# A change to a kernel

A Trainium2 kernel in raw Bass. Each change is traced through the code before it is run; then its result is given, and at the end why.

## The inputs

From the reference program:

~~~python
kernel_name = 'mk_gnn_resnorm_d4_gnn_r32_6e6a53'
~~~

The reference program's inputs, by name, type and shape:

~~~text
x: float32 [3125, 16]
src: int32 [103125]
dst: int32 [103125]
edge_attr_16: float32 [103125, 16]
edge_attr_8: float32 [103125, 8]
edge_type_230: int32 [103125]
edge_type_8: int32 [103125]
node_vec1: float32 [3125, 1]
L1_gnn_W1: float32 [8, 16, 32]
L1_gnn_root1: float32 [16, 32]
L1_gnn_b1: float32 [32]
L1_gnn_W2: float32 [8, 32, 16]
L1_gnn_root2: float32 [32, 16]
L1_gnn_b2: float32 [16]
L2_gnn_rel_weight: float32 [230, 16, 16]
L2_gnn_loop_weight: float32 [16, 16]
L2_gnn_rel_emb: float32 [230, 16]
L3_gnn_W_msg_tp: float32 [16, 8, 16]
L3_gnn_W_msg_lin: float32 [16, 16]
L3_gnn_W_upd_tp: float32 [16, 16, 16]
L3_gnn_W_upd_lin: float32 [16, 16]
~~~

## The kernel

This version passes the check below. Parts that the changes do not touch are left out, as marked.

~~~python
from contextlib import ExitStack
import concourse.bass as bass
from concourse import mybir
F32 = mybir.dt.float32
BF16 = mybir.dt.bfloat16
I32 = mybir.dt.int32
ALU = mybir.AluOpType
ACT = mybir.ActivationFunctionType
AX_X = mybir.AxisListType.X
RMAX = bass.bass_isa.ReduceOp.max
P = 128
N_NODES = 3125
N_EDGES = 103125
NW = -(-N_NODES // P)
T = -(-N_EDGES // P)
G = 13
NG = T // G
assert T % G == 0 and NG % 2 == 0
ON_CHIP = {"l1a": 7}
MAX_ON = max(ON_CHIP.values())
RUN = 3
RUNS = -(-G // RUN)
D = 16
R1 = 8
H1 = 32
R2 = 230
A8 = 8
BANK = 512
WIDE = NW * R1 * D
BN = P // R1
NB = P * NW // BN
BW = P // BN
F = D + 1
BANK_B = BANK // F - 1
BANKS_B = -(-NB // BANK_B)
SUMS_B = BANKS_B * BANK_B
# ... lines 37 to 39 left out
F0 = D + R1
BANK_B0 = BANK // F0 - 1
BANKS_B0 = -(-NB0 // BANK_B0)
assert NB0 % BANKS_B0 == 0 and NB0 // BANKS_B0 == BANK_B0
NB_HALF = NB // 2
SHIFT0 = P - BN0
SHIFT = P - BN
MOVE = SUMS_B * F
WIN_B = 8
GF = WIN_B * F
SUMS = NB + WIN_B
NEAR = G * 2 * F
CHUNKS = 4
WPC = 7
XW = WPC * D
SLOTS = [(0, 4), (4, 7)]
KEY0 = 2 * P
TAB = R2 * D
CH = (TAB + D) // 8
LAST_TAB = TAB - 7 * CH
K1 = D + 1
KX = 3 * K1
KS = 2 * KX
C = 0.01
EPS = 1e-6
MIN_NORM = 1e-10
BALL_EPS = 1e-5
LN_EPS = 1e-5
MAXN = (1.0 - BALL_EPS) / 0.1
SMALL_ATANH = 0.2
SUB = [(0, 7), (7, G)]
NHALF = 2 * NG
SUB_MAX = 7
# ... lines 73 to 75 left out
ZWIN = 49
ZROUND = 28
WIN64 = 64
PB = 100
NBT = BLK8 // PB
LD = LO8 * D
def build(nc, x, dst, src, src_flat, dst_flat, first_flat, tile_first, attr16, attr8, rel230, rel8, w1, root1, b1, w2,
          root2, b2, relw, loopw, relemb, wz, lin_diag, upd_diag, ulin_diag, out):
    x_table = nc.dram_tensor("x_table", [P * NW, D], F32, kind="Internal").ap()
    y_table = nc.dram_tensor("y_table", [P * NW * R1, D], F32, kind="Internal").ap()
    t_table = nc.dram_tensor("t_table", [P * NW * R2, D], F32, kind="Internal").ap()
    z_nodes = nc.dram_tensor("z_nodes", [P * NW, D], F32, kind="Internal").ap()
    near_rows = nc.dram_tensor("near_rows", [P, T], BF16, kind="Internal").ap()
    window_rows = nc.dram_tensor("window_rows", [P, T], BF16, kind="Internal").ap()
    inv_table = nc.dram_tensor("inv_table", [P * NW, R1], F32, kind="Internal").ap()
    lane_rows = nc.dram_tensor("lane_rows", [P, T], BF16, kind="Internal").ap()
    ctx = ExitStack()
    with ctx:
        def sb(name, shape, dt=F32):
            return ctx.enter_context(nc.sbuf_tensor(name, shape, dt))
        def sem(name):
            return ctx.enter_context(nc.semaphore(name))
        edge_keys = sb("edge_keys", [P, 6 * T])
        rel_f, rel230_f, dst_key, dst_blk, dst_key0, dst_blk0 = [edge_keys[:, i * T:(i + 1) * T] for i in range(6)]
# ... lines 100 to 116 left out
        hot_lane = sb("hot_lane", [P, 2, G, P])
# ... lines 118 to 124 left out
        count = sb("count", [P, 2 * P])
# ... lines 126 to 129 left out
        zeros = sb("zeros", [P, BANK])
# ... lines 131 to 145 left out
        node_work = sb("node_work", [P, 5 * NW * D + NW * F])
# ... lines 147 to 158 left out
        acc = ctx.enter_context(nc.psum_tensor("acc", [P, 7 * BANK], F32))
        misc = ctx.enter_context(nc.psum_tensor("misc", [P, BANK], F32))
# ... lines 161 to 208 left out
        hot8 = [hot_small[:, s * SUB_MAX * LO8:(s + 1) * SUB_MAX * LO8] for s in range(2)]
        own = 3 * (TAB + D) // 2
        hot_T, lane_row, chosen = [], [], []
        for s in range(2):
            hot_T.append([big[:, own + c * MAX_ON * P // 2:own + (c + 1) * MAX_ON * P // 2].bitcast(BF16) for c in range(CHUNKS)])
            own += CHUNKS * MAX_ON * P // 2
            lane_row.append(big[:, own:own + MAX_ON * P // 2].bitcast(BF16))
            own += MAX_ON * P // 2
            chosen.append(big[:, own:own + 4 * XW])
            own += 4 * XW
        x_part = [big[:, own + i * CHUNKS * XW // 2:own + (i + 1) * CHUNKS * XW // 2].bitcast(BF16) for i in range(3)]
        own += 3 * CHUNKS * XW // 2
        x_rest = big[:, own:own + CHUNKS * XW]
        own += CHUNKS * XW
        assert own <= T * D
        acc_g = [acc[:, s * BANK:s * BANK + GF] for s in range(2)]
        hot_flat = hot_lane[:, :, :, :].rearrange("p s k e -> p (s k e)")
        flat_i = hot_flat[:, 0:T].bitcast(I32)
        flat_b = hot_flat[:, T:T + T // 2].bitcast(BF16)
        own_flat = 2 * T
        dst_flat_i = hot_flat[:, own_flat:own_flat + T].bitcast(I32)
        first_flat_i = big[:, 0:T].bitcast(I32)
        near_b = rows[:, :, :, :].rearrange("p s k d -> p (s k d)")[:, 0:T // 2].bitcast(BF16)
        window_b = msg[:, :, :, :].rearrange("p s k d -> p (s k d)")[:, 0:T // 2].bitcast(BF16)
        near_row = [hot_flat[:, s * G * P:s * G * P + G * P // 2].bitcast(BF16) for s in range(2)]
        window_row = [hot_flat[:, s * G * P + G * P // 2:(s + 1) * G * P].bitcast(BF16) for s in range(2)]
        int_a = moving[:, 0, 0:T].bitcast(I32)
        int_b = moving[:, 0, T:2 * T].bitcast(I32)
        int_c = moving[:, 0, 2 * T:3 * T].bitcast(I32)
        int_d = moving[:, 0, 3 * T:4 * T].bitcast(I32)
        int_e = moving[:, 1, 0:T].bitcast(I32)
# ... lines 240 to 256 left out
        s_posed = sem("node_product_ready")
        s_tangent = sem("tangent_transposed")
        s_wsplit = sem("weight_parts_ready")
        s_wstack = sem("weight_parts_stacked")
        s_table = sem("table_source_ready")
        s_written = sem("table_written")
        s_index = sem("gather_rows_ready")
        s_landed = {ph: [sem(f"rows_landed_{ph}_{s}") for s in range(2)] for ph in ("l1a", "l1b", "l2", "l3")}
        PH = ("l0", "l1a", "l1b", "l2", "l3")
        s_ready = {ph: sem(f"messages_ready_{ph}") for ph in PH}
        s_used = {ph: sem(f"messages_used_{ph}") for ph in PH}
        s_wready = {ph: sem(f"wide_ready_{ph}") for ph in PH}
        s_wused = {ph: sem(f"wide_used_{ph}") for ph in PH}
        s_step = {ph: sem(f"message_step_{ph}") for ph in PH}
        s_summed = sem("sums_complete")
        s_summed3 = sem("sums_by_source_complete")
        s_widesum = sem("wide_sums_out")
        s_evac = {ph: sem(f"group_sums_added_{ph}") for ph in ("l1a", "l1b", "l2")}
        s_sumread = sem("sums_read")
        s_norm = sem("squared_norms_ready")
        s_tanh = sem("tanh_ready")
        s_stat = sem("table_operand_ready")
        s_tabps = sem("table_product_ready")
        s_ev_a = sem("table_evacuated_by_scalar")
        s_ev_v = sem("table_evacuated_by_vector")
        s_tabst = [sem(f"table_stored_{s}") for s in range(2)]
        s_nrow = [sem(f"dst_rows_loaded_{s}") for s in range(2)]
        s_wrow = [sem(f"window_rows_loaded_{s}") for s in range(2)]
        s_hotdst = sem("dst_one_hot_ready")
        s_zps = sem("z_product_ready")
        s_zhigh = sem("z_high_ready")
# ... lines 288 to 321 left out
        def upper(ap):
            return ap.bitcast(BF16).rearrange("p (n two) -> p n two", two=2)[:, :, 1]
        def pairs(eng, body, peel=2, tail=0):
            for g in range(peel):
                body(g, g % 2, g // 2)
            with eng.Fori(peel // 2, (NG - tail) // 2) as i:
                body(2 * i, 0, i)
                body(2 * i + 1, 1, i)
            for g in range(NG - tail, NG):
                body(g, g % 2, g // 2)
        def windows(eng, body):
            body(0, 0, 0)
            body(1, 1, 0)
            with eng.Fori(1, NW // 2) as i:
                body(2 * i, 0, i)
                body(2 * i + 1, 1, i)
            body(NW - 1, 0, NW // 2)
        def later(g):
            return not isinstance(g, int) or g >= 2
        def not_first(g):
            return not isinstance(g, int) or g >= 1
        def has_next(g, n=1):
            return not isinstance(g, int) or g + n < NG
        def at(g):
            return bass.ds(g * G, G)
        COLUMNS = {"l1a": D, "l1b": D, "l2": F}
        totals_b = sums_b[:, 0:NB, 0:D]
        def rel_ps(r):
            return misc[:, 0:NW * D] if r == R1 - 1 else acc[:, r * BANK:r * BANK + NW * D]
        def near(s):
            return moving_flat[:, s * NEAR:(s + 1) * NEAR].rearrange("p (k b f) -> p k b f", b=2, f=F)
        def near0(s):
            return moving[:, s, 0:G * 2 * F0].rearrange("p (k b f) -> p k b f", b=2, f=F0)
        def wide0(s):
            return moving[:, s, 0:NB0 * F0].rearrange("p (b f) -> p b f", f=F0)
        def gathered(ph, s, j, near_path):
            bank = acc[:, (2 + 2 * s + j) * BANK:(2 + 2 * s + j) * BANK + 4 * XW] if near_path else misc[:, 0:4 * XW]
            return bank
        def wide(s):
            return moving[:, s, 0:NB * F].rearrange("p (b f) -> p b f", f=F)
        @block.sync
        def _(sp):
# ... lines 364 to 385 left out
            sp.dma_start(big[:, :], attr16).then_inc(s_attr16, 16)
            sp.wait_ge(s_table, 1)
            sp.dma_start(x_table.rearrange("(p w) d -> p (w d)", p=P),
                         xc[:, :, :].rearrange("p w d -> p (w d)")).then_inc(s_written, 16)
# ... lines 390 to 399 left out
            def load_lanes(ph):
                n = ON_CHIP[ph]
                flat = lane_rows.rearrange("(o p) t -> o (p t)", o=1).rearrange("o (g e) -> o g e", g=NG)
                def load(g, s, i):
                    if later(g):
                        sp.wait_ge(s_hotT[ph], g - 1)
                    frm = flat[:, bass.ds(g, 1), (G - n) * P:].rearrange("o g e -> o (g e)")
                    sp.dma_start(lane_row[s][:, 0:n * P], frm.partition_broadcast(P)).then_inc(s_lrow[ph][s], 16)
                pairs(sp, load)
            load_lanes("l1a")
            sp.wait_ge(s_table, 2)
            sp.dma_start(y_table.rearrange("(p w) d -> p (w d)", p=P), moving[:, 0, 0:WIDE]).then_inc(s_written, 16)
            t_rows = t_table.rearrange("(p w r) d -> p w (r d)", p=P, w=NW)
            def store(w, s, i):
                sp.wait_ge(s_ev_a, 4 * (w + 1))
                sp.wait_ge(s_ev_v, 4 * (w + 1))
                sp.dma_start(t_rows[:, bass.ds(w, 1), :], stage[s][:, None, :]).then_inc(s_tabst[s], 16)
            windows(sp, store)
            sp.wait_ge(s_tabst[0], 16 * (NW // 2 + 1))
            sp.wait_ge(s_tabst[1], 16 * (NW // 2))
            sp.dma_start(big[:, 0:T * A8], attr8).then_inc(s_attr8, 16)
            sp.wait_ge(s_table, 3)
            sp.dma_start(z_nodes.rearrange("(w p) d -> p w d", p=P), xc[:, :, :]).then_inc(s_written, 16)
            sp.wait_ge(s_written, 48)
# ... lines 424 to 427 left out
            def group_of(of, g):
                return of[:, g:g + 1, :].rearrange("o g e -> o (g e)").partition_broadcast(P)
# ... lines 430 to 438 left out
            for s in range(2):
                sp.wait_ge(s_wrow[s], 16 * NG // 2)
            sp.wait_ge(s_out, 1)
            sp.dma_start(out, out_b).then_inc(s_done, 16)
            sp.wait_ge(s_done, 16)
        @block.gpsimd
        def _(pool):
# ... lines 446 to 456 left out
            def gather(ph, table):
                tiles = G - ON_CHIP.get(ph, 0)
                for g in range(NG):
# ... lines 460 to 463 left out
                    for k in range(tiles):
# ... lines 465 to 468 left out
                        ).then_inc(s_landed[ph][s], 16)
                pool.wait_ge(s_landed[ph][0], 16 * tiles * NG // 2)
                pool.wait_ge(s_landed[ph][1], 16 * tiles * NG // 2)
            pool.wait_ge(s_index, 1)
            pool.wait_ge(s_written, 16)
            gather("l1a", x_table)
            pool.wait_ge(s_index, 2)
            pool.wait_ge(s_written, 32)
            gather("l1b", y_table)
            pool.wait_ge(s_tangent, 1)
            def operand(w, s, i):
                if later(w):
                    pool.wait_ge(s_tabps, 8 * (w - 1))
                nc.gpsimd.tensor_copy(stat[:, s, :], tan_stack_T[:, bass.ds(w, 1), :].rearrange("p o e -> p (o e)")
                                      ).then_inc(s_stat, 1)
            windows(pool, operand)
            pool.wait_ge(s_index, 3)
            pool.wait_ge(s_tabst[0], 16 * (NW // 2 + 1))
            pool.wait_ge(s_tabst[1], 16 * (NW // 2))
            gather("l2", t_table)
            pool.wait_ge(s_table, 3)
            def split(q, h):
                n = SUB[h][1] - SUB[h][0]
                pool.wait_ge(s_spread, q + 1)
                if not isinstance(q, int) or q >= 2:
                    pool.wait_ge(s_used3, q - 1)
                nc.gpsimd.tensor_tensor(rest[h][:, 0:n * P], spread[h][:, 0:n * P], upper(spread[h])[:, 0:n * P],
                                        ALU.subtract).then_inc(s_rest, 1)
                pool.wait_ge(s_rest, q + 1)
                nc.gpsimd.tensor_tensor(tail[h][:, 0:n * P], rest[h][:, 0:n * P], upper(rest[h])[:, 0:n * P],
                                        ALU.subtract).then_inc(s_tail, 1)
            for g in range(NG):
                split(2 * g, 0)
                split(2 * g + 1, 1)
        @block.scalar
        def _(act):
            served = [0]
            def function(out_, in_, func, scale=1.0):
                served[0] += 1
                act.wait_ge(s_toact, served[0])
                nc.scalar.activation(out_, in_, func, scale=scale).then_inc(s_fromact, 1)
            function(s_["g"][:, :], s_["f"][:, :], ACT.Sqrt)
            function(s_["d"][:, :], s_["c"][:, :], ACT.Sqrt)
            function(s_["d"][:, :], s_["c"][:, :], ACT.Sqrt)
            function(s_["c"][:, :], s_["b"][:, :], ACT.Sqrt, scale=C)
            function(s_["g"][:, :], s_["f"][:, :], ACT.Ln)
            def evacuate(w, s, i):
                if later(w):
                    act.wait_ge(s_tabst[s], 16 * i)
                for c in (0, 2, 4, 6):
                    act.wait_ge(s_tabps, 8 * w + c + 1)
                    nc.scalar.copy(stage[s][:, c * CH:(c + 1) * CH], acc[:, c * BANK:c * BANK + CH]).then_inc(s_ev_a, 1)
            windows(act, evacuate)
            function(s_["c"][:, :], s_["b"][:, :], ACT.Sqrt, scale=C)
            function(s_["d"][:, :], s_["c"][:, :], ACT.Tanh)
            def hyperbolic(g, s, i):
                act.wait_ge(s_norm, g + 1)
                nc.scalar.activation(col["z"][:, :], col["ssc"][:, :], ACT.Sqrt, scale=C).then_inc(s_tanh, 1)
                act.wait_ge(s_tanh, 2 * g + 1)
                nc.scalar.activation(col["t"][:, :], col["z"][:, :], ACT.Tanh).then_inc(s_tanh, 1)
            pairs(act, hyperbolic)
            function(s_["c"][:, :], s_["b"][:, :], ACT.Sqrt)
            function(s_["d"][:, :], s_["c"][:, :], ACT.Sqrt)
            for r, (u0, u1) in enumerate(((0, ZROUND), (ZROUND, ZWIN))):
                act.wait_ge(s_zps, r + 1)
                nc.scalar.copy(z_part[0][:, u0 * P:u1 * P], acc[:, 0:(u1 - u0) * P]).then_inc(s_zhigh, 1)
                act.wait_ge(s_zrest, r + 1)
                nc.scalar.copy(z_part[1][:, u0 * P:u1 * P], z_rest[:, u0 * P:u1 * P]).then_inc(s_zmid, 1)
            act.wait_ge(s_zlow, 2)
            def silu(q, h):
                n = (SUB[h][1] - SUB[h][0]) * D
                act.wait_ge(s_pre, q + 1)
                if not isinstance(q, int) or q >= 2:
                    act.wait_ge(s_spread, q - 1)
                nc.scalar.activation(msg_l3[h][:, 0:n], msg_pre[h][:, 0:n], ACT.Silu,
                                     scale=float((D * A8) ** -0.5)).then_inc(s_silu, 1)
            def distance(g):
                if not_first(g):
                    act.wait_ge(s_hoteven, g)
                for k in range(SUB_MAX):
                    last = nc.scalar.activation(away[:, k * BLK8:(k + 1) * BLK8], count_c[:, :], ACT.Abs, scale=-1.0,
                                                bias=src_blk8[:, bass.ds(g * G + k, 1)])
                last.then_inc(s_away, 1)
            def one_hot(g, s):
                act.wait_ge(s_away, g + 1)
                if later(g):
                    act.wait_ge(s_used3, 2 * g - 3)
                nc.scalar.activation(hot_even[s][:, :], away[:, :], ACT.Relu, bias=1.0, scale=-2.0).then_inc(s_hoteven, 1)
            distance(0)
            one_hot(0, 0)
            def last_layer(g, s, i):
                silu(2 * g, 0)
                if has_next(g):
                    distance(g + 1)
                silu(2 * g + 1, 1)
                if has_next(g):
                    one_hot(g + 1, 1 - s)
# ... lines 566 to 570 left out
        def _(dve):
            V = nc.vector
            steps = [0]
            asked = [0]
            def link(ins):
                steps[0] += 1
                ins.then_inc(s_dve, 1)
                dve.wait_ge(s_dve, steps[0])
            def to_act(ins):
                asked[0] += 1
                ins.then_inc(s_toact, 1)
                dve.wait_ge(s_fromact, asked[0])
            def bc(ap, n):
                return ap[:, :, None].to_broadcast([P, ap.shape[1], n])
            def layer_norm(v):
                link(V.reduce_sum(s_["a"][:, :], v, AX_X))
                link(V.tensor_scalar(s_["a"][:, :], s_["a"][:, :], 1.0 / D, None, ALU.mult))
                link(V.tensor_tensor(na[:, :, :], v, bc(s_["a"], D), ALU.subtract))
                link(V.tensor_tensor(ncx[:, :, :], na[:, :, :], na[:, :, :], ALU.mult))
                link(V.reduce_sum(s_["b"][:, :], ncx[:, :, :], AX_X))
                to_act(V.tensor_scalar(s_["c"][:, :], s_["b"][:, :], 1.0 / D, LN_EPS, ALU.mult, ALU.add))
                link(V.reciprocal(s_["e"][:, :], s_["d"][:, :]))
                link(V.tensor_tensor(xc[:, :, :], na[:, :, :], bc(s_["e"], D), ALU.mult))
# ... lines 594 to 601 left out
            def bits(to, ids, op, n):
                link(V.tensor_scalar(int_t, ids, n, None, op))
                link(V.tensor_copy(to, int_t))
            SHR = ALU.arith_shift_right
# ... lines 606 to 656 left out
            def first_columns(to, bank_b, banks, f):
                link(V.tensor_scalar(flt_t, flt_w, float(bank_b), None, ALU.is_ge))
                for b in range(2, banks):
                    link(V.scalar_tensor_tensor(flt_t, flt_w, float(b * bank_b), flt_t, ALU.is_ge, ALU.add))
                link(V.tensor_scalar(flt_t, flt_t, float(BANK - bank_b * f), None, ALU.mult))
                link(V.scalar_tensor_tensor(flt_t, flt_w, float(f), flt_t, ALU.mult, ALU.add))
                link(V.tensor_copy(to, flt_t.rearrange("p (g k) -> p g k", k=G)[:, :, 0:G:RUN]))
# ... lines 664 to 693 left out
            narrow = dve.value_load(flag_i[0:1, 0:1], min_val=0, max_val=1)
            def hot_of(to, n, keys):
                return V.tensor_tensor(to, count[:, None, 0:n].to_broadcast([P, G, n]),
                                       keys[:, :, None].to_broadcast([P, G, n]), ALU.is_equal)
            NORM_STEPS = 11
            def norms(s, g, base):
                v = rows[:, s, :, :]
                n = [0]
                def step(ins):
                    n[0] += 1
                    ins.then_inc(s_step["l2"], 1)
                    dve.wait_ge(s_step["l2"], base + n[0])
                step(V.tensor_tensor(sq_e[:, :, :], v, v, ALU.mult))
                step(V.reduce_sum(col["ss"][:, :], sq_e[:, :, :], AX_X))
                V.tensor_scalar(col["ssc"][:, :], col["ss"][:, :], MIN_NORM, None, ALU.max).then_inc(s_norm, 1)
                dve.wait_ge(s_tanh, 2 * g + 2)
                step(V.reciprocal(col["rz"][:, :], col["z"][:, :]))
                step(V.tensor_tensor(col["u"][:, :], col["t"][:, :], col["rz"][:, :], ALU.mult))
                step(V.tensor_tensor(col["a"][:, :], col["u"][:, :], col["u"][:, :], ALU.mult))
                step(V.tensor_tensor(col["a"][:, :], col["a"][:, :], col["ss"][:, :], ALU.mult))
                step(V.tensor_scalar(col["q"][:, :], col["a"][:, :], -C, 1.0 + EPS, ALU.mult, ALU.add))
                step(V.reciprocal(col["q"][:, :], col["q"][:, :]))
                step(V.tensor_scalar(msg[:, s, :, D], col["q"][:, :], 2.0, None, ALU.mult))
                step(V.tensor_tensor(col["f"][:, :], msg[:, s, :, D], col["u"][:, :], ALU.mult))
                step(V.tensor_tensor(msg[:, s, :, 0:D], v, bc(col["f"], D), ALU.mult))
                assert n[0] == NORM_STEPS
# ... lines 720 to 732 left out
            def keep(ph, g, s, j, near_path):
                k0, k1 = SLOTS[j]
                n = k1 - k0
                if j == 0:
                    dve.wait_ge(s_hotw[ph], g + 1)
                dve.wait_ge(s_allw[ph], 2 * g + j + 1)
                if not isinstance(g, int) or g >= 1:
                    dve.wait_ge(s_row[ph], 2 * g + j - 1)
                V.tensor_tensor(chosen[j][:, 0:n * XW].rearrange("p (t d w) -> p t d w", d=D, w=WPC),
                                gathered(ph, s, j, near_path)[:, 0:n * XW].rearrange("p (t d w) -> p t d w", d=D, w=WPC),
                                hot_window[:, k0:k1, :][:, :, None, :].to_broadcast([P, n, D, WPC]), ALU.mult
                                ).then_inc(s_kept[ph], 1)
            def own_row(ph, g, s, j):
                k0, k1 = SLOTS[j]
                at0 = G - ON_CHIP[ph]
                dve.wait_ge(s_kept[ph], 2 * g + j + 1)
                V.reduce_sum(rows[:, s, at0 + k0:at0 + k1, :],
                             chosen[j][:, 0:(k1 - k0) * XW].rearrange("p (t d w) -> p t d w", d=D, w=WPC), AX_X
                             ).then_inc(s_row[ph], 1)
            def own_rows(ph, g, s, near_path):
                keep(ph, g, s, 0, near_path)
                keep(ph, g, s, 1, near_path)
                own_row(ph, g, s, 0)
                own_row(ph, g, s, 1)
            def add_group(ph, g, s, off):
                dve.wait_ge(s_used[ph], g + 1)
                dve.wait_ge(s_evac[ph], g + 1)
                to = sums_flat[:, bass.ds(off, GF)]
                V.tensor_tensor(to, to, acc_g[s], ALU.add).then_inc(s_evac[ph], 1)
            def group_at(g):
                loads[0] += 1
                first = dve.alloc_register(f"group_column_{loads[0]}")
                dve.load([first], group_off[0:1, bass.ds(g, 1)])
                return dve.snap(first, donate=True, min_val=0, max_val=(NB - 1) * F)
            loads = [0]
            rel_hot = hot_small[:, G * 2:G * (2 + R1)].rearrange("p (k r) -> p k r", k=G)
            def near_first():
                blocks = hot_small[:, 0:G * 2].rearrange("p (k b) -> p k b", k=G)
                def group(g, s, i):
                    if not_first(g):
                        dve.wait_ge(s_ready["l0"], g)
                    if later(g):
                        dve.wait_ge(s_used["l0"], g - 1)
                    hot_of(blocks, 2, dst_blk0[:, at(g)])
                    hot_of(rel_hot, R1, rel_f[:, at(g)]).then_inc(s_step["l0"], 1)
                    hot_of(hot_lane[:, s, :, 0:BN0], BN0, dst_key0[:, at(g)])
                    dve.wait_ge(s_step["l0"], g + 1)
                    for c0, c1, val in ((0, D, attr16_sb[:, at(g), :]), (D, F0, rel_hot)):
                        last = V.tensor_tensor(near0(s)[:, :, :, c0:c1],
                                               blocks[:, :, :, None].to_broadcast([P, G, 2, c1 - c0]),
                                               val[:, :, None, :].to_broadcast([P, G, 2, c1 - c0]), ALU.mult)
                    last.then_inc(s_ready["l0"], 1)
                pairs(dve, group)
            def wide_first():
                hot = hot_wide[:, 0:NB0]
                def group(g, s, i):
                    if not_first(g):
                        dve.wait_ge(s_ready["l0"], g)
                    if later(g):
                        dve.wait_ge(s_wused["l0"], G * (g - 1))
                    hot_of(hot_lane[:, s, :, 0:BN0], BN0, dst_key0[:, at(g)])
                    hot_of(rel_hot, R1, rel_f[:, at(g)])
                    for k in range(G):
                        tile = G * g + k
                        one = bass.ds(tile, 1)
                        if k:
                            dve.wait_ge(s_wready["l0"], tile)
                        if not isinstance(g, int) or tile >= 2:
                            dve.wait_ge(s_wused["l0"], tile - 1)
                        mv = wide0((s * G + k) % 2)
                        V.tensor_tensor(hot, count[:, 0:NB0], dst_blk0[:, one].to_broadcast([P, NB0]),
                                        ALU.is_equal).then_inc(s_step["l0"], 1)
                        dve.wait_ge(s_step["l0"], G * g + k + 1)
                        for c0, c1, val in ((0, D, attr16_sb[:, one, :]), (D, F0, rel_hot[:, k:k + 1, :])):
                            last = V.tensor_tensor(mv[:, :, c0:c1], hot[:, :, None].to_broadcast([P, NB0, c1 - c0]),
                                                   val.to_broadcast([P, NB0, c1 - c0]), ALU.mult)
                        last.then_inc(s_wready["l0"], 1)
                    dve.wait_ge(s_wready["l0"], G * (g + 1))
                    V.memset(tick[:, :], 0.0).then_inc(s_ready["l0"], 1)
                pairs(dve, group)
            def near_messages(ph):
                before = NORM_STEPS if ph == "l2" else 0
                on = ON_CHIP.get(ph, 0)
                def group(g, s, i):
                    if not_first(g):
                        off = group_at(g - 1)
                        dve.wait_ge(s_ready[ph], g)
                    if later(g):
                        dve.wait_ge(s_used[ph], g - 1)
                    hot_of(hot_lane[:, s, :, :], P, dst_key[:, at(g)])
                    dve.wait_ge(s_landed[ph][s], 16 * (G - on) * (i + 1))
                    if on:
                        dve.wait_ge(s_row[ph], 2 * g + 2)
                    val = rows[:, s, :, :]
                    if ph == "l2":
                        norms(s, g, (before + 1) * g)
                        val = msg[:, s, :, :]
                    mv = near(s)
                    f = val.shape[2]
                    blocks = hot_small[:, 0:G * 2].rearrange("p (k b) -> p k b", k=G)
                    hot_of(blocks, 2, dst_blk[:, at(g)]).then_inc(s_step[ph], 1)
                    dve.wait_ge(s_step[ph], (before + 1) * (g + 1))
                    V.tensor_tensor(mv[:, :, :, 0:f], blocks[:, :, :, None].to_broadcast([P, G, 2, f]),
                                    val[:, :, None, :].to_broadcast([P, G, 2, f]), ALU.mult).then_inc(s_ready[ph], 1)
                    if not_first(g):
                        add_group(ph, g - 1, 1 - s, off)
                    if on and has_next(g):
                        own_rows(ph, g + 1, 1 - s, True)
                        if has_next(g, 2):
                            lanes_hot(ph, g + 2, s, i + 1)
                V.memset(sums_flat, 0.0).then_inc(s_evac[ph], 1)
                if on:
                    lanes_hot(ph, 0, 0, 0)
                    own_rows(ph, 0, 0, True)
                    lanes_hot(ph, 1, 1, 0)
                pairs(dve, group, tail=2 if on else 0)
                add_group(ph, NG - 1, 1, group_at(NG - 1))
                dve.wait_ge(s_evac[ph], NG + 1)
            def wide_messages(ph):
                before = NORM_STEPS if ph == "l2" else 0
                hot = hot_wide[:, :]
                on = ON_CHIP.get(ph, 0)
                def group(g, s, i):
                    if not_first(g):
                        dve.wait_ge(s_ready[ph], g)
                    if later(g):
                        dve.wait_ge(s_wused[ph], G * (g - 1))
                    if on:
                        own_rows(ph, g, s, False)
                        if has_next(g):
                            lanes_hot(ph, g + 1, 1 - s, i + s)
                        dve.wait_ge(s_row[ph], 2 * g + 2)
                    dve.wait_ge(s_landed[ph][s], 16 * (G - on) * (i + 1))
                    if ph == "l2":
                        norms(s, g, (before + G) * g)
                    hot_of(hot_lane[:, s, :, :], P, dst_key[:, at(g)])
                    for k in range(G):
                        tile = G * g + k
                        one = bass.ds(tile, 1)
                        val = msg[:, s, k:k + 1, :] if ph == "l2" else rows[:, s, k:k + 1, :]
                        f = val.shape[2]
                        if k:
                            dve.wait_ge(s_wready[ph], tile)
                        if not isinstance(g, int) or tile >= 2:
                            dve.wait_ge(s_wused[ph], tile - 1)
                        mv = wide((s * G + k) % 2)
                        V.tensor_tensor(hot, count[:, 0:NB], dst_blk[:, one].to_broadcast([P, NB]),
                                        ALU.is_equal).then_inc(s_step[ph], 1)
                        dve.wait_ge(s_step[ph], (before + G) * g + before + k + 1)
                        V.tensor_tensor(mv[:, :, 0:f], hot[:, :, None].to_broadcast([P, NB, f]),
                                        val.to_broadcast([P, NB, f]), ALU.mult).then_inc(s_wready[ph], 1)
                    dve.wait_ge(s_wready[ph], G * (g + 1))
                    V.memset(tick[:, :], 0.0).then_inc(s_ready[ph], 1)
                if on:
                    lanes_hot(ph, 0, 0, 0)
                pairs(dve, group, tail=2 if on else 0)
                n = PH.index(ph)
                dve.wait_ge(s_summed, n + 1)
# ... lines 891 to 897 left out
            def messages(ph):
                with dve.If(narrow):
                    near_messages(ph) if ph != "l0" else near_first()
                with dve.Else():
                    wide_messages(ph) if ph != "l0" else wide_first()
            def split_features():
                rest = x_rest.rearrange("p (c d w) -> p c d w", d=D, w=WPC)
                link(V.memset(x_rest, 0.0))
                whole = NW // WPC
                V.tensor_copy(rest[:, 0:whole, :, :], xc[:, 0:whole * WPC, :].rearrange("p (c w) d -> p c d w", w=WPC))
                link(V.tensor_copy(rest[:, whole, :, 0:NW - whole * WPC], xc[:, whole * WPC:, :].rearrange("p w d -> p d w")))
                for i in range(3):
                    ins = V.tensor_copy(x_part[i], x_rest)
                    if i < 2:
                        link(ins)
                        link(V.tensor_tensor(x_rest, x_rest, x_part[i], ALU.subtract))
                ins.then_inc(s_xpart, 1)
            def to_tensor(ins):
                posed[0] += 1
                ins.then_inc(s_topose, 1)
                dve.wait_ge(s_posed, posed[0])
            posed = [0]
            def flat(ap):
                return ap.rearrange("p w d -> p (w d)")
# ... lines 922 to 941 left out
            layer_norm(nb[:, :, :])
            V.tensor_copy(x_one[:, :, 0:D], xc[:, :, :]).then_inc(s_table, 1)
            split_features()
            link(V.tensor_scalar(inv_rel[:, :, :], counts, 1.0, None, ALU.max))
# ... lines 946 to 967 left out
            V.tensor_copy(flat(base2[:, :, :]), misc[:, 0:NW * D])
            V.tensor_copy(moving[:, 0, 0:WIDE], acc[:, 0:WIDE]).then_inc(s_table, 1)
            dve.wait_ge(s_table, 2)
            to_tensor(V.memset(tick[:, :], 0.0))
            link(V.tensor_copy(inv_key[:, :], misc[:, 0:NB]))
# ... lines 973 to 1008 left out
            def evacuate(w, s, i):
                if later(w):
                    dve.wait_ge(s_tabst[s], 16 * i)
                for c in (1, 3, 5):
                    dve.wait_ge(s_tabps, 8 * w + c + 1)
                    V.tensor_copy(stage[s][:, c * CH:(c + 1) * CH], acc[:, c * BANK:c * BANK + CH]).then_inc(s_ev_v, 1)
                dve.wait_ge(s_tabps, 8 * w + 8)
                V.tensor_copy(loopv[:, bass.ds(w, 1), :].rearrange("p o d -> p (o d)"), misc[:, LAST_TAB:CH])
                V.tensor_copy(stage[s][:, 7 * CH:TAB], misc[:, 0:LAST_TAB]).then_inc(s_ev_v, 1)
# ... lines 1018 to 1027 left out
            def rest_of_network(near_path):
# ... lines 1029 to 1059 left out
                layer_norm(nb[:, :, :])
                V.memset(tick[:, :], 0.0).then_inc(s_table, 1)
                dve.wait_ge(s_table, 3)
                to_tensor(V.memset(tick[:, :], 0.0))
                V.tensor_copy(nodeT[0:D, :, :].rearrange("p w e -> p (w e)"), acc[0:D, 0:NW * P]).then_inc(s_topose, 1)
# ... lines 1065 to 1073 left out
                def window_hots(q, g, h, s, i):
                    k0, k1 = SUB[h]
                    dve.wait_ge(s_hotdst, g + 1)
                    dve.wait_ge(s_wrow[s], 16 * (i + 1))
                    for w in range(NW):
                        if not isinstance(q, int) or NW * q + w >= 2:
                            dve.wait_ge(s_wzused, NW * q + w - 1)
                        V.scalar_tensor_tensor(hot_wz[w % 2][:, 0:(k1 - k0) * P], window_row[s][:, k0 * P:k1 * P], float(w),
                                               hot_dst[s][:, k0 * P:k1 * P], ALU.is_equal, ALU.mult).then_inc(s_wz, 1)
                def spread_out(q, h):
                    n = SUB[h][1] - SUB[h][0]
                    dve.wait_ge(s_hot8, q + 1)
                    dve.wait_ge(s_silu, q + 1)
                    if not isinstance(q, int) or q >= 2:
                        dve.wait_ge(s_used3, q - 1)
                    V.tensor_tensor(spread[h][:, 0:n * P].rearrange("p (k l d) -> p k l d", l=LO8, d=D),
                                    hot8[h][:, 0:n * LO8].rearrange("p (k l) -> p k l", l=LO8)[:, :, :, None
                                                                                               ].to_broadcast([P, n, LO8, D]),
                                    msg_l3[h][:, 0:n * D].rearrange("p (k d) -> p k d", d=D)[:, :, None, :
                                                                                             ].to_broadcast([P, n, LO8, D]),
                                    ALU.mult).then_inc(s_spread, 1)
                def dst_hots(g, s, i):
                    dve.wait_ge(s_nrow[s], 16 * (i + 1))
                    V.tensor_scalar(hot_dst[s], near_row[s], part[:, 0:1], None, ALU.is_equal).then_inc(s_hotdst, 1)
# ... lines 1098 to 1128 left out
                def last_layer(g, s, i):
                    half(2 * g, g, 0, s, i)
                    half(2 * g + 1, g, 1, s, i)
# ... lines 1132 to 1151 left out
                def by_node(ap):
                    return ap.rearrange("p (n d) -> p n d", d=D)
                def over(ap):
                    return ap[:, :, None].to_broadcast([PB, NBT * LO8, D])
# ... lines 1156 to 1170 left out
        def _(pe):
            M = nc.tensor
# ... lines 1173 to 1178 left out
            def clear(banks):
                for b in range(banks):
                    M.matmul(acc[:, b * BANK:(b + 1) * BANK], zeros[:, 0:P], zeros[:, :], start=True, stop=True)
            def add(to, lanes, mv):
                return M.matmul(to, lanes, mv, start=False, stop=False, skip_group_check=True)
            def close(done):
                M.matmul(acc[:, 0:P], zeros[:, 0:P], zeros[:, 0:P], start=False, stop=True,
                         skip_group_check=True).then_inc(done, 1)
            def on_chip(ph, g, s, j, near_path):
                k0, k1 = SLOTS[j]
                if j == 0:
                    pe.wait_ge(s_hotT[ph], g + 1)
                if near_path:
                    if later(g):
                        pe.wait_ge(s_kept[ph], 2 * g + j - 3)
                elif not isinstance(g, int) or 2 * g + j >= 1:
                    pe.wait_ge(s_kept[ph], 2 * g + j)
                to = gathered(ph, s, j, near_path)
                for k in range(k0, k1):
                    for c in range(CHUNKS):
                        for i in range(3):
                            last = M.matmul(to[:, (k - k0) * XW:(k - k0 + 1) * XW], hot_T[s][c][:, k * P:(k + 1) * P],
                                            x_part[i][:, c * XW:(c + 1) * XW], start=(c == 0 and i == 0),
                                            stop=(c == CHUNKS - 1 and i == 2))
                last.then_inc(s_allw[ph], 1)
            def scatter_first():
                def near_group(g, s, i):
                    loads[0] += 1
                    first = [pe.alloc_register(f"first_column_{loads[0]}_{k}") for k in range(RUNS)]
                    pe.load(first, first_off0[0:1, bass.ds(g, 1), :])
                    cols = [pe.snap(r, donate=True, min_val=0, max_val=BANKS_B0 * BANK - 2 * F0) for r in first]
                    pe.wait_ge(s_ready["l0"], g + 1)
                    for k in range(G):
                        last = add(acc[0:BN0, bass.ds(cols[k // RUN], 2 * F0)], hot_lane[:, s, k, 0:BN0],
                                   near0(s)[:, k, :, :].rearrange("p b f -> p (b f)"))
                    last.then_inc(s_used["l0"], 1)
                def wide_group(g, s, i):
                    for k in range(G):
                        pe.wait_ge(s_wready["l0"], G * g + k + 1)
                        mv = wide0((s * G + k) % 2)
                        for b in range(BANKS_B0):
                            last = add(acc_bank[0:BN0, b, 0:BANK_B0 * F0], hot_lane[:, s, k, 0:BN0],
                                       mv[:, b * BANK_B0:(b + 1) * BANK_B0, :].rearrange("p b f -> p (b f)"))
                        last.then_inc(s_wused["l0"], 1)
                clear(BANKS_B0)
                with pe.If(narrow):
                    pairs(pe, near_group)
                with pe.Else():
                    pairs(pe, wide_group)
                close(s_summed)
            def scatter(ph, near_path=None):
                f = COLUMNS[ph]
                on = ON_CHIP.get(ph, 0)
                def near_group(g, s, i):
                    loads[0] += 1
                    first = [pe.alloc_register(f"first_column_{loads[0]}_{k}") for k in range(RUNS)]
                    pe.load(first, first_off[0:1, bass.ds(g, 1), :])
                    cols = [pe.snap(r, donate=True, min_val=0, max_val=(WIN_B - 2) * F) for r in first]
                    if on and has_next(g):
                        on_chip(ph, g + 1, 1 - s, 0, True)
                        on_chip(ph, g + 1, 1 - s, 1, True)
                    if later(g):
                        pe.wait_ge(s_evac[ph], g)
                    M.matmul(acc_g[s], zeros_b[:, 0:P], zeros_b[:, 0:GF], start=True, stop=False, skip_group_check=True)
                    pe.wait_ge(s_ready[ph], g + 1)
                    for k in range(G):
                        to = acc_g[s][:, bass.ds(cols[k // RUN], 2 * F)].rearrange("p (b f) -> p b f", f=F)
                        last = add(to[:, :, 0:f], hot_lane[:, s, k, :], near(s)[:, k, :, 0:f])
                    last.then_inc(s_used[ph], 1)
                def wide_group(g, s, i):
                    if on:
                        on_chip(ph, g, s, 0, False)
                        on_chip(ph, g, s, 1, False)
                    for k in range(G):
                        pe.wait_ge(s_wready[ph], G * g + k + 1)
                        mv = wide((s * G + k) % 2)
                        for b in range(BANKS_B):
                            n = min(BANK_B, NB - b * BANK_B)
                            to = acc_bank[:, b, 0:n * F].rearrange("p (b f) -> p b f", f=F)
                            last = add(to[:, :, 0:f], hot_lane[:, s, k, :], mv[:, b * BANK_B:b * BANK_B + n, 0:f])
                        last.then_inc(s_wused[ph], 1)
                def near_sweep():
                    if on:
                        on_chip(ph, 0, 0, 0, True)
                        on_chip(ph, 0, 0, 1, True)
                    pairs(pe, near_group, tail=2 if on else 0)
                def wide_sweep():
                    clear(BANKS_B)
                    pairs(pe, wide_group)
                    close(s_summed)
                if near_path is not None:
                    near_sweep() if near_path else wide_sweep()
                    return
                with pe.If(narrow):
                    near_sweep()
                with pe.Else():
                    wide_sweep()
            def to_nodes(to, of, r):
                for b in range(BW):
                    last = M.matmul(to, select[:, r, SHIFT - BN * b:SHIFT - BN * b + P],
                                    of[:, b:NB:BW, :], start=(b == 0), stop=(b == BW - 1))
                return last
            def operand_ready():
                turn[0] += 1
                pe.wait_ge(s_topose, turn[0])
            def transposes(block_of, n):
                for w in range(NW):
                    last = M.transpose(acc[0:n, w * P:(w + 1) * P], block_of(w), ident[:, :])
                last.then_inc(s_posed, 1)
# ... lines 1288 to 1295 left out
            pe.wait_ge(s_xpart, 1)
            scatter("l1a")
            pe.wait_ge(s_weights, 12 * 16)
            operand_ready()
# ... lines 1300 to 1330 left out
            def table(w, s, i):
                pe.wait_ge(s_stat, w + 1)
                for c in range(8):
                    if not_first(w):
                        if c % 2:
                            pe.wait_ge(s_ev_v, 4 * (w - 1) + c // 2 + 1)
                        else:
                            pe.wait_ge(s_ev_a, 4 * (w - 1) + c // 2 + 1)
                    to = misc[:, 0:CH] if c == 7 else acc[:, c * BANK:c * BANK + CH]
                    M.matmul(to, stat[:, s, :], w_high_mid[:, c * CH:(c + 1) * CH], start=True, stop=False)
                    M.matmul(to, stat[0:KX, s, :], w_low[:, c * CH:(c + 1) * CH], start=False, stop=True
                             ).then_inc(s_tabps, 1)
            windows(pe, table)
            pe.wait_ge(s_sumread, 2)
            def rest_of_network(near_path):
# ... lines 1346 to 1363 left out
                def first_windows(g):
                    loads[0] += 1
                    first = [pe.alloc_register(f"first_column_{loads[0]}_{k}") for k in range(RUNS)]
                    pe.load(first, first_off_z[0:1, bass.ds(g, 1), :])
                    return [pe.snap(r, donate=True, min_val=0, max_val=(ZWIN - 1) * P) for r in first]
                def near_z(q, g, h, s, cols):
                    k0, k1 = SUB[h]
                    if h == 0:
                        pe.wait_ge(s_hotdst, g + 1)
                    if not_first(g):
                        pe.wait_ge(s_prod, q - 1)
                    for k in range(k0, k1):
                        for i in range(3):
                            last = M.matmul(zg_ps[h][:, (k - k0) * P:(k - k0 + 1) * P], hot_dst[s][:, k * P:(k + 1) * P],
                                            z_part[i][:, bass.ds(cols[k // RUN], P)], start=(i == 0), stop=(i == 2))
                    last.then_inc(s_zg, 1)
                def wide_z(q, g, h):
# ... lines 1381 to 1386 left out
                    for w in range(NW):
# ... lines 1388 to 1392 left out
                        last.then_inc(s_wzused, 1)
                    M.matmul(tick_ps, zeros[:, 0:P], zeros[:, 0:1], start=True, stop=True).then_inc(s_zg, 1)
                def add_by_src(q, h, s, i):
                    k0, k1 = SUB[h]
                    pe.wait_ge(s_hoteven if h == 0 else s_hotodd, i + 1)
                    pe.wait_ge(s_tail, q + 1)
                    hot = hot_odd[s] if h else hot_even[s]
                    for k in range(k1 - k0):
                        for part_of in (upper(spread[h]), upper(rest[h]), tail[h]):
                            last = add(acc_src, part_of[:, k * P:(k + 1) * P], hot[:, k * BLK8:(k + 1) * BLK8])
                    last.then_inc(s_used3, 1)
                def last_layer(g, s, i):
                    cols = first_windows(g) if near_path else None
                    for h in range(2):
                        near_z(2 * g + h, g, h, s, cols) if near_path else wide_z(2 * g + h, g, h)
                        if not_first(g):
                            add_by_src(2 * g + h - 2, h, 1 - s, g - 1)
# ... lines 1410 to 1442 left out
def kernel(x, src, dst, edge_attr_16, edge_attr_8, edge_type_230, edge_type_8, node_vec1, L1_gnn_W1, L1_gnn_root1,
# ... lines 1444 to 1448 left out
    def edges(a, fill):
        a = np.asarray(a)
        pad = np.full((P * T - N_EDGES,) + a.shape[1:], fill, a.dtype)
        a = np.concatenate([a, pad]).reshape(T, P, -1)
        return np.ascontiguousarray(a.transpose(1, 0, 2).reshape(P, -1))
    def nodes(a):
        a = np.asarray(a)
        a = np.concatenate([a, np.zeros((P * NW - N_NODES, a.shape[1]), a.dtype)]).reshape(NW, P, -1)
        return np.ascontiguousarray(a.transpose(1, 0, 2).reshape(P, -1))
# ... lines 1458 to 1461 left out
    def flat(a):
        a = np.asarray(a)
        return np.concatenate([a, np.full(P * T - N_EDGES, past, a.dtype)]).reshape(P, T)
    def diagonal(a):
        a = np.asarray(a)
        out = np.zeros((LO8, D, LO8, a.shape[1]), a.dtype)
        for l in range(LO8):
            out[l, :, l, :] = a
        return out.reshape(LO8 * D, LO8 * a.shape[1])
# ... lines 1471 to 1489 left out
    args = {k: nc.dram_tensor("in_" + k, a.shape, mybir.dt.from_np(a.dtype), kind="ExternalInput").ap()
            for k, a in arrays.items()}
    out = nc.dram_tensor("out", [PB, NBT * LD], F32, kind="ExternalOutput").ap()
# ... lines 1493 to 1497 left out
~~~

## The check

Each version is built for the chip and then run in the instruction-level simulator with its race detector on. The run must end, and the outputs must be finite and agree with the reference within bounds. A version can fail by a data race, a semaphore race, a deadlock, NaN or inf, wrong values, a read of memory that it has not written, or a refusal by the build. The simulator fills memory that was never written with NaN and refuses most reads of bytes that still belong to an earlier tile.

## Change 1, to the kernel above

~~~diff
--- before.py
+++ after.py
@@ -16,7 +16,7 @@
 G = 13
 NG = T // G
 assert T % G == 0 and NG % 2 == 0
-ON_CHIP = {"l1a": 7}
+ON_CHIP = {"l1a": 8}
 MAX_ON = max(ON_CHIP.values())
 RUN = 3
 RUNS = -(-G // RUN)
@@ -52,7 +52,7 @@
 CHUNKS = 4
 WPC = 7
 XW = WPC * D
-SLOTS = [(0, 4), (4, 7)]
+SLOTS = [(0, 4), (4, 8)]
 KEY0 = 2 * P
 TAB = R2 * D
 CH = (TAB + D) // 8
@@ -221,6 +221,7 @@
         x_rest = big[:, own:own + CHUNKS * XW]
         own += CHUNKS * XW
         assert own <= T * D
+        lane_far = node_work[:, 0:G * P // 2].bitcast(BF16)
         acc_g = [acc[:, s * BANK:s * BANK + GF] for s in range(2)]
         hot_flat = hot_lane[:, :, :, :].rearrange("p s k e -> p (s k e)")
         flat_i = hot_flat[:, 0:T].bitcast(I32)
@@ -269,6 +270,8 @@
         s_wused = {ph: sem(f"wide_used_{ph}") for ph in PH}
         s_step = {ph: sem(f"message_step_{ph}") for ph in PH}
         s_summed = sem("sums_complete")
+        s_far = sem("lane_distance_ready")
+        s_lanehot = {ph: sem(f"lane_one_hot_ready_{ph}") for ph in ("l1a", "l1b")}
         s_summed3 = sem("sums_by_source_complete")
         s_widesum = sem("wide_sums_out")
         s_evac = {ph: sem(f"group_sums_added_{ph}") for ph in ("l1a", "l1b", "l2")}
@@ -509,6 +512,24 @@
                 nc.scalar.activation(out_, in_, func, scale=scale).then_inc(s_fromact, 1)
             function(s_["g"][:, :], s_["f"][:, :], ACT.Sqrt)
             function(s_["d"][:, :], s_["c"][:, :], ACT.Sqrt)
+            def lane_hots(n, ph):
+                def group(g, s, i):
+                    if n or not_first(g):
+                        act.wait_ge(s_lanehot[ph] if not_first(g) else s_lanehot["l1a"], g if not_first(g) else NG)
+                    for k in range(G):
+                        last = nc.scalar.activation(lane_far[:, k * P:(k + 1) * P], count[:, 0:P], ACT.Abs, scale=-1.0,
+                                                    bias=dst_key[:, bass.ds(g * G + k, 1)])
+                    last.then_inc(s_far, 1)
+                    if later(g):
+                        act.wait_ge(s_used[ph], g - 1)
+                    act.wait_ge(s_far, n * NG + g + 1)
+                    nc.scalar.activation(hot_lane[:, s, :, :].rearrange("p k e -> p (k e)"), lane_far, ACT.Relu, bias=1.0,
+                                         scale=-1.0).then_inc(s_lanehot[ph], 1)
+                pairs(act, group)
+            act.wait_ge(s_table, 1)
+            lane_hots(0, "l1a")
+            act.wait_ge(s_used["l1a"], NG)
+            lane_hots(1, "l1b")
             function(s_["d"][:, :], s_["c"][:, :], ACT.Sqrt)
             function(s_["c"][:, :], s_["b"][:, :], ACT.Sqrt, scale=C)
             function(s_["g"][:, :], s_["f"][:, :], ACT.Ln)
@@ -819,7 +840,8 @@
                         dve.wait_ge(s_ready[ph], g)
                     if later(g):
                         dve.wait_ge(s_used[ph], g - 1)
-                    hot_of(hot_lane[:, s, :, :], P, dst_key[:, at(g)])
+                    if ph == "l2":
+                        hot_of(hot_lane[:, s, :, :], P, dst_key[:, at(g)])
                     dve.wait_ge(s_landed[ph][s], 16 * (G - on) * (i + 1))
                     if on:
                         dve.wait_ge(s_row[ph], 2 * g + 2)
@@ -865,7 +887,7 @@
                     dve.wait_ge(s_landed[ph][s], 16 * (G - on) * (i + 1))
                     if ph == "l2":
                         norms(s, g, (before + G) * g)
-                    hot_of(hot_lane[:, s, :, :], P, dst_key[:, at(g)])
+                        hot_of(hot_lane[:, s, :, :], P, dst_key[:, at(g)])
                     for k in range(G):
                         tile = G * g + k
                         one = bass.ds(tile, 1)
@@ -1241,6 +1263,8 @@
                         pe.wait_ge(s_evac[ph], g)
                     M.matmul(acc_g[s], zeros_b[:, 0:P], zeros_b[:, 0:GF], start=True, stop=False, skip_group_check=True)
                     pe.wait_ge(s_ready[ph], g + 1)
+                    if ph != "l2":
+                        pe.wait_ge(s_lanehot[ph], g + 1)
                     for k in range(G):
                         to = acc_g[s][:, bass.ds(cols[k // RUN], 2 * F)].rearrange("p (b f) -> p b f", f=F)
                         last = add(to[:, :, 0:f], hot_lane[:, s, k, :], near(s)[:, k, :, 0:f])
@@ -1249,6 +1273,8 @@
                     if on:
                         on_chip(ph, g, s, 0, False)
                         on_chip(ph, g, s, 1, False)
+                    if ph != "l2":
+                        pe.wait_ge(s_lanehot[ph], g + 1)
                     for k in range(G):
                         pe.wait_ge(s_wready[ph], G * g + k + 1)
                         mv = wide((s * G + k) % 2)
@@ -1257,6 +1283,8 @@
                             to = acc_bank[:, b, 0:n * F].rearrange("p (b f) -> p b f", f=F)
                             last = add(to[:, :, 0:f], hot_lane[:, s, k, :], mv[:, b * BANK_B:b * BANK_B + n, 0:f])
                         last.then_inc(s_wused[ph], 1)
+                    if ph != "l2":
+                        add(acc[:, 0:P], zeros[:, 0:P], zeros[:, 0:P]).then_inc(s_used[ph], 1)
                 def near_sweep():
                     if on:
                         on_chip(ph, 0, 0, 0, True)
~~~

### Trace

1. Hunks in order.
 - `ON_CHIP` goes 7 to 8, so `MAX_ON` is 8. `SLOTS` becomes (0,4),(4,8).
 - `lane_far` is a bf16 view of `node_work[:, 0:832]`.
 - New semaphores are `s_far` and `s_lanehot` for l1a and l1b.
 - ACT gains `lane_hots`, run twice between its second and third `function`. It reads `count` and `dst_key`, and writes `lane_far` and `hot_lane`.
 - DVE drops `hot_of(hot_lane...)` for l1a and l1b on both paths.
 - PE gains waits on `s_lanehot`. The wide path gains a zero `add` that increments `s_used`.

2. Does `big` still hold the on-chip region? T = 806, NG = 62, XW = 112. `own` starts at 3*3696/2 = 5544. Per slot: hot_T 4*8*64 = 2048, lane_row 512, chosen 448, so 3008. Two slots reach 11560. x_part adds 672 for 12232, and x_rest adds 448 for 12680. The limit is T*D = 12896, so the assert holds.

3. Does the second slot fit? n = 4 gives 4*112 = 448 columns of `chosen[1]`, whose size is 4*XW = 448. `gathered` returns 448 columns of a 512-column bank. Each of the four accumulation groups there ends before the next starts, so clearing the written bits of the bank does no harm. Tiles k = 4..7 slice `hot_T[s][c]` up to 8*128 = 1024, its full width.

4. Do the counts follow? Pool gathers `G - 8` = 5 tiles, and DVE waits for 16*5*(i+1). The final wait on each slot is 16*5*31, matching 31 groups. `own_row` writes rows 5..8 and then 9..12, so all 13 are filled. SP loads 1024 lane values from offset 5*128. `lanes_hot` and the declaration of `hot_window` are left out, so their widths cannot be read.

5. Are the ACT operands legal and the values right? Abs(key - count) is 0 at the match and at least 1 elsewhere. bf16 rounding cannot turn a nonzero integer into 0. Relu(1 - x) gives 1 or 0. The output `hot_lane` is F32 in SBUF, and the bias is a [P,1] column. `dst_key` and `count` were prepared before the network phases, and ACT starts after `s_table` 1. The value equals the former `is_equal` result.

6. `lane_far` reuse inside a phase, n = 0. At g = 0 there is no first wait; 13 Abs run and the last raises `s_far` to 1. The Relu waits for 1 and raises `s_lanehot` to 1. At g = 1 the wait is `s_lanehot` >= 1, so the earlier Relu has finished reading. At g = 30 the waits are 30 and `s_far` 31. At g = 61 they are 61 and 62. The ScalarE queue is strict FIFO in the Trainium skill's PSUM page, and only the last Abs carries the increment. The intermediate Abs write disjoint columns. For n = 1, g = 0 waits for `s_lanehot["l1a"]` >= 62, and `s_far` targets begin at 63. These counts agree.

7. `hot_lane` reuse. At g = 2 ACT waits for `s_used` >= 1, so group 0 has left slot 0. At g = 61 it waits for 60, so group 59 is done. PE waits for `s_lanehot` >= g+1 before the adds. At the phase change ACT waits for `s_used["l1a"]` >= 62, so both slots are free. The first l1a write comes after `s_table` 1. By then `split_features` is about to overwrite `big`, which held attr16, so the l0 sweep lies behind it; its exact closing wait is left out.

8. Wide path: after each group's 13 tiles PE issues a zero add into `acc[:, 0:P]` and increments `s_used`, 62 times. It follows `clear`, has `start=False` and adds zero. ACT's waits can therefore be met on that path as well. DVE still waits `s_wused` for its own buffers.

9. Does dropping `hot_of` on DVE lose an order? On the near path `s_ready` previously covered `hot_lane`; the new `s_lanehot` wait covers it. `near(s)` is still guarded by `s_used`, and `s_step` targets do not count the removed instruction. For l2 `hot_of` remains on both paths.

10. Can ACT block DVE? DVE's second `to_act` is in `layer_norm(nb)` before `s_table` 1, matching function 2. Function 3 is served only after the whole of l1b. A `to_act` between l1a and l1b would hang. The printed part of the gap (`base2`, the y copy, `inv_key`) has none, and the third function is a layer-norm Sqrt, which belongs naturally after l1b. The rest is left out.

11. Who else uses `node_work[:, 0:832]`? It is declared as `5*NW*D + NW*F`: five node arrays of 400 columns and one of 425. Columns 0..831 therefore cover two arrays of that size and part of a third. The names carved from it are in left-out lines. `layer_norm` uses node-sized `na`, `ncx` and `xc`; candidates are these and `nb`.

12. First entry: ACT starts Abs on `s_table` >= 1. At that time SP reads `xc` for `x_table`, and `split_features` reads `xc`. If `xc` lay in the low columns this would collide. The layout is not shown. The scratch arrays `na` and `ncx` are dead there.

13. Second entry: after PE raises `s_used["l1a"]` to 62, ACT passes and writes `lane_far` for l1b group 0. It then continues into group 1 and the Abs of group 2. It stops at `s_used["l1b"]` >= 1. In the same interval DVE runs `add_group` for group 61 and the node work of the first graph layer. That work leads to `base2`, the copy into `moving` and `s_table` 2. It has to turn sums into node operands, for which the node scratch exists. Which event orders those accesses with ACT's? ACT waits neither for `s_evac` nor for `s_table` 2, and DVE waits for neither `s_far` nor `s_lanehot`. No printed line orders the two engines in the gap. ACT's wait says that PE has finished its matmuls, not that DVE has done its work in the gap. If DVE touches any of those 832 columns there, the writes are concurrent. The deciding DVE lines are left out.

14. After l1b the region is safe: the last Relu precedes PE's `s_lanehot` >= 62, then `s_used` 62, which DVE's `add_group` awaits.

15. Weighing: space, slot widths, loop counts, values and `hot_lane` ownership all close. Two doubts remain. The larger is `lane_far` over node scratch, above all in the l1a-to-l1b gap where ACT runs ahead on `s_used` alone. The lesser is a `to_act` hidden in that gap. The aliasing cannot be proven from printed lines, but an unordered write to shared node scratch is the likeliest first failure. The forecast leans to a data race between ACT and DVE on `node_work`.

Verdict before the run: it fails with a data race (chance of passing: 44 in 100).

### Result

The version passed the check. It also gave the right result on a Trainium2 chip.

## Why change 1 passed

A near version failed with a data race:

~~~text
RaceCondition: Single-core race (core 0)
READ(hot_lane) without proper synchronization with prior op WRITE(hot_lane) which is Activation instruction #884, but this READ is only synchronized with Activation instructions through #856.
Prior Instruction I-7559 : ACT Activation wait:S[lane_distance_ready]>=63 out=[dt.float32@hot_lane_set:[[3328, 128], [1, 1664]]] in=[dt.bfloat16@node_work_set:[[4850, 128], [1, 1664]], 1, -1, 0] func=ActivationFunctionType.Relu  update:S[lane_one_hot_ready_l1b]++1
[cut]
~~~

From that version to this one:

~~~diff
--- before.py
+++ after.py
@@ -529,4 +529,5 @@
             act.wait_ge(s_table, 1)
             lane_hots(0, "l1a")
+            act.wait_ge(s_used["l1a"], NG)
             lane_hots(1, "l1b")
             function(s_["d"][:, :], s_["c"][:, :], ACT.Sqrt)
~~~

The place most likely to break was the start of the second ACT sweep. `later(g)` is false for groups 0 and 1, so the `s_used[ph]` wait inside `lane_hots` does not guard the first write of either slot. At l1b group 0 the remaining waits are `s_lanehot["l1a"]` >= 62 and `s_far` >= 63, both raised by ACT itself. They say nothing about PE. The line that orders both slots is `act.wait_ge(s_used["l1a"], NG)`: PE raises that semaphore to 62 only after group 61's matmuls.

The near version lacks only this line. Its message names the write as a Relu with `lane_distance_ready>=63`, which is l1b group 0, slot 0. A group is 13 Abs and one Relu, so after two functions group 60's Relu is #2+61*14 = #856, and l1b's first is #884. The reader, synchronized through #856, is likely PE's matmul of l1a group 60, also slot 0.

The rule is the code's slot reuse plus the message. The earlier kernel was protected because DVE wrote `hot_lane`, and `add_group` for group 61 awaited `s_used` 62 on the near path. The wide path waited on `s_summed`.

The trace in hindsight. Step 7 reached the real hazard and its guard. Step 15 went wrong: it turned step 13's "No printed line orders the two engines in the gap" into a forecast race on `node_work`, although step 13 had left open whether DVE touches columns 0 to 831 between the sweeps. The printed gap work names `base2`, `moving`, `misc` and `inv_key`, none of them shown as a view of `node_work`. Between ACT and DVE accesses to SBUF such as these, a missing order is a fault only with a shared byte, and no printed line supplied one. The passing run reported no such race, and the chip result was right.

Step 6 leans on the FIFO queue for the completion of twelve Abs that carry no increment. The Trainium skill's PSUM page states a strict FIFO queue; its VectorE page says a ScalarE accumulator result can be read stale by the next op. The count on the last Abs was accepted by the simulator, and the one chip result was right; neither is a general proof. Step 14's closing wait in `add_group` holds for the near path only; the wide path waits on `s_summed`.

To carry over. When the writer of a double-buffered tile moves to another engine and the sweep runs twice, check the first two trips of the second sweep, where the in-loop reuse wait is skipped, for a wait on the reader's last count of the first sweep.
